# A change to a kernel

A Trainium2 kernel in Tile for eight cores. Each change is traced through the code before it is run; then its result is given, and at the end why.

## The inputs

From the reference program:

~~~python
kernel_name = 'mk_cond_resid_d2_seqx_r4_0ea8bd'
~~~

The reference program's inputs, by name, type and shape, before any split over the cores:

~~~text
x: bfloat16 [2, 1024, 256]
cond_1024: bfloat16 [2, 256]
L0_cond_gate_w: bfloat16 [768, 4]
L0_cond_gate_b: bfloat16 [4]
L0_cond_time_w: bfloat16 [256, 8]
L0_cond_time_b: bfloat16 [8]
L0_cond_ew1: bfloat16 [4, 256, 1024]
L0_cond_eb1: bfloat16 [4, 1024]
L0_cond_ew2: bfloat16 [4, 1024, 256]
L0_cond_eb2: bfloat16 [4, 256]
L0_cond_sw1: bfloat16 [256, 1024]
L0_cond_sb1: bfloat16 [1024]
L0_cond_sw2: bfloat16 [1024, 256]
L0_cond_sb2: bfloat16 [256]
L1_cond_weight: bfloat16 [1, 256, 256, 1]
~~~

## The kernel

This version passes the check below.

~~~python
import concourse.bass as bass
import concourse.tile as tile
from concourse import mybir
from concourse.libnrt import PhysicalAddress, get_dma_mask_from_physical, logical_to_physical_core_id
from concourse.masks import make_identity
F32 = mybir.dt.float32
BF16 = mybir.dt.bfloat16
U32 = mybir.dt.uint32
I32 = mybir.dt.int32
ALU = mybir.AluOpType
ACTF = mybir.ActivationFunctionType
AX = mybir.AxisListType
ET = mybir.EngineType
def input_shard_spec():
    return {"x": ("core_a", None, None), "cond_1024": ("core_a", None)}
def compute(tc, v):
    nc = tc.nc
    sb, ps, res, ident, ti, i4i = v["sb"], v["ps"], v["res"], v["ident"], v["ti"], v["i4i"]
    x, cond, lw = v["x"], v["cond"], v["lw"]
    gw, gb, tw, tb = v["gw"], v["gb"], v["tw"], v["tb"]
    ew1, eb1, ew2, eb2 = v["ew1"], v["eb1"], v["ew2"], v["eb2"]
    sw1, sw2, b1s, b2s, yB, tgb = (v[n] for n in ("sw1", "sw2", "b1s", "b2s", "yB", "tgb"))
    eb1r = v["eb1r"]
    V, S, T, SP = nc.vector, nc.scalar, nc.tensor, nc.sync
    xs = sb.tile([128, 8, 256], BF16, name="xs")
    xt = x[0].rearrange("(p t) d -> p t d", t=8)
    thirds = ((0, 2), (256, 2), (512, 4))
    w1s = [sb.tile([128, 2, 128 * n], BF16, name=f"w1s{c}") for c, n in thirds]
    w2s = [sb.tile([128, n, 256], BF16, name=f"w2s{c}") for c, n in thirds]
    cT = sb.tile([128, 2], BF16, name="cT")
    twt = sb.tile([128, 2, 8], BF16, name="twt")
    gwt = sb.tile([128, 3, 2, 4], BF16, name="gwt")
    lwt = sb.tile([128, 2, 256], BF16, name="lwt")
    sw1v = sw1.rearrange("(k p) h -> p k h", p=128)
    warm = sb.tile([128, 16], F32, name="warm")
    V.memset(warm[:], 0.0)
    warm2 = sb.tile([128, 16], F32, name="warm2")
    S.activation(warm2[:], warm[:], ACTF.Gelu_apprx_tanh)
    S.dma_start(out=cT[:], in_=cond[0].rearrange("(p k) -> p k", k=2))
    SP.dma_start(out=xs[:, 0:4, :], in_=xt[:, 0:4, :])
    SP.dma_start(out=xs[:, 4:8, :], in_=xt[:, 4:8, :])
    S.dma_start(out=twt[:], in_=tw.rearrange("(p k) m -> p k m", k=2))
    SP.dma_start(out=gwt[:], in_=gw.rearrange("(c p k) e -> p c k e", c=3, k=2))
    for w, (c, n) in zip(w1s, thirds):
        SP.dma_start(out=w[:], in_=sw1v[:, :, c : c + 128 * n])
    for w, (c, n) in zip(w2s, thirds):
        SP.dma_start(out=w[:], in_=sw2[c : c + 128 * n, :].rearrange("(p j) d -> p j d", j=n))
    wz = sb.tile([128, 512], BF16, name="wz")
    V.memset(wz[:], 0.0)
    one1 = sb.tile([128, 1], F32, name="one1")
    V.memset(one1[:], 1.0)
    half1 = sb.tile([128, 1], F32, name="half1")
    V.memset(half1[:], 0.5)
    onesb = sb.tile([1, 128], BF16, name="onesb")
    V.memset(onesb[:], 1.0)
    twosb = sb.tile([128, 128], BF16, name="twosb")
    V.memset(twosb[:], 2.0)
    sc0 = sb.tile([128, 8], BF16, name="sc0")
    V.memset(sc0[:], 0.0)
    V.memset(sc0[0:1, 0:4], 1.0)
    rn = sb.tile([128, 3], F32, name="rn")
    V.memset(rn[:, 0:1], 0.5 / 1024.0)
    V.memset(rn[:, 1:3], 0.5 / 683.0)
    bc8 = sb.tile([128, 8], F32, name="bc8")
    V.memset(bc8[:], 0.0)
    V.memset(bc8[0:1, 4:8], -1.0e30)
    gr = sb.tile([128, 8], F32, name="gr")
    V.memset(gr[:], 0.0)
    ind = sb.tile([128, 8, 4], BF16, name="ind")
    V.memset(ind[:], 1.0)
    hlf = sb.tile([128, 2], F32, name="hlf")
    V.memset(hlf[:], -0.5)
    pid_v = V.partition_id()
    lt = sb.tile([128, 8], F32, name="lt")
    V.tensor_scalar(lt[:], ti[:], 341.0, None, op0=ALU.is_lt)
    V.scalar_tensor_tensor(
        ind[:, :, 1], ti[:], 682.0, lt[:], op0=ALU.is_ge, op1=ALU.add
    )
    V.tensor_scalar(ind[:, :, 2], ti[:], 341.0, None, op0=ALU.is_ge)
    i4 = sb.tile([1, 4], F32, name="i4")
    V.tensor_copy(i4[:], i4i[:])
    wps = ps.tile([128, 512], F32, name="wps0", tag="h", bufs=4)
    for _ in range(6):
        T.matmul(wps[:], lhsT=wz[:, 0:128], rhs=wz[:], start=True, stop=True)
    sps = [ps.tile([128, 3], F32, name=f"sps{k}", tag="m", bufs=2) for k in range(2)]
    mps = ps.tile([128, 8], F32, name="mps", tag="y", bufs=2)
    xo = sb.tile([128, 2, 256], BF16, name="xo")
    xT = sb.tile([128, 2, 256], BF16, name="xT")
    xsv = xs[:].rearrange("p (s q) d -> p s q d", s=2)
    def own(s):
        V.tensor_copy(xo[:, s, :].unsqueeze(1), xsv[:, s, bass.ds(pid_v % 4, 1), :])
    def sums(s):
        for k in range(2):
            for t in range(4 * s, 4 * s + 4):
                T.matmul(
                    sps[k][:], lhsT=xs[:, t, k::2], rhs=ind[:, t, 0:3],
                    start=(t == 0), stop=(t == 7),
                )
    def xpose(s):
        xTp = ps.tile([128, 2, 128], BF16, name=f"xTp{s}", tag="h", bufs=4)
        for k in range(2):
            T.transpose(xTp[:, k, :], xo[:, s, k * 128 : (k + 1) * 128], ident[:])
        S.activation(xT[:, :, s * 128 : (s + 1) * 128], xTp[:], ACTF.Copy)
    th = sb.tile([128, 2], F32, name="th")
    S.activation(th[:], cT[:], ACTF.Tanh, scale=0.5)
    sl = sb.tile([128, 2], F32, name="sl")
    slh = sb.tile([128, 2], BF16, name="slh")
    sll = sb.tile([128, 2], BF16, name="sll")
    gwn = sb.tile([128, 4, 2, 3], F32, name="gwn")
    gp = sb.tile([128, 4, 7], F32, name="gp")
    gr0 = sb.tile([128, 4], F32, name="gr0")
    V.memset(gp[:], 0.0)
    class Mlp:
        def __init__(self, w1, w2, b1, groups, name):
            self.b1, self.name = b1, name
            self.h = sb.tile([128, 8, 256], BF16, name=f"h{name}")
            self.w1s = [
                w1(c, 128 * n)[:, :, j::n] for c, n in groups for j in range(n)
            ]
            self.w2s = [w2(c, n)[:, j, :] for c, n in groups for j in range(n)]
        def first(self, o, i, tok):
            for k in range(2):
                T.matmul(
                    o, lhsT=self.w1s[i][:, k, :], rhs=xT[:, k, tok],
                    start=(k == 0), stop=(k == 1),
                )
        def gelu(self, hp, i, tok=slice(0, 256)):
            S.activation(
                self.h[:, i, tok], hp, ACTF.Gelu_apprx_tanh, bias=self.b1[:, i : i + 1]
            )
        def up(self, js):
            hp = ps.tile([128, 2, 256], F32, name=f"hp{self.name}{js[0]}", tag="h", bufs=4)
            for u, i in enumerate(js):
                self.first(hp[:, u, :], i, slice(0, 256))
            for u, i in enumerate(js):
                self.gelu(hp[:, u, :], i)
        def down(self, cols=slice(0, 256), tag="y", bufs=2, js=range(8), y=None):
            y = y or [
                ps.tile([128, 512], F32, name=f"y{self.name}{s}{cols.start}", tag=tag, bufs=bufs)
                for s in range(2)
            ]
            w = cols.stop - cols.start
            for i in js:
                for s in range(2):
                    T.matmul(
                        y[s][:, 0:w],
                        lhsT=self.h[:, i, s * 128 : (s + 1) * 128],
                        rhs=self.w2s[i][:, cols],
                        start=(i == 0),
                        stop=(i == 7),
                    )
            return y
    w1sd, w2sd = ({c: t for (c, _), t in zip(thirds, w)} for w in (w1s, w2s))
    msh = Mlp(lambda c, w: w1sd[c][:], lambda c, n: w2sd[c][:], b1s, thirds, "s")
    own(0)
    sums(0)
    xpose(0)
    V.scalar_tensor_tensor(sl[:], th[:], 1.0, cT[:], op0=ALU.add, op1=ALU.mult)
    V.scalar_tensor_tensor(slh[:], th[:], 1.0, cT[:], op0=ALU.add, op1=ALU.mult)
    V.tensor_sub(sll[:], sl[:], slh[:])
    own(1)
    sums(1)
    T.matmul(mps[:], lhsT=twosb[:], rhs=sc0[:], start=True, stop=False)
    T.matmul(mps[:], lhsT=twosb[:], rhs=tgb[:, 0:8], start=False, stop=False)
    for part in (slh, sll):
        for k in range(2):
            T.matmul(
                mps[:], lhsT=part[:, k : k + 1].broadcast_to([128, 128]), rhs=twt[:, k, :],
                start=False, stop=(part is sll and k == 1),
            )
    xpose(1)
    hp = [ps.tile([128, 2, 128], F32, name=f"hps{s}", tag="h", bufs=4) for s in range(2)]
    tok = [slice(128 * s, 128 * s + 128) for s in range(2)]
    for i in range(2):
        msh.first(hp[0][:, i, :], i, tok[0])
    for i in range(2):
        msh.gelu(hp[0][:, i, :], i, tok[0])
    V.tensor_scalar(gp[0:1, :, 6], tgb[0:1, 8:12], 0.5, None, op0=ALU.mult)
    V.tensor_tensor(
        gwn[:], gwt[:].rearrange("p c k e -> p e k c"),
        rn[:].unsqueeze(1).unsqueeze(2).broadcast_to([128, 4, 2, 3]), op=ALU.mult,
    )
    for k in range(2):
        V.tensor_tensor(
            gp[:, :, 3 * k : 3 * k + 3], sps[k][:].unsqueeze(1).broadcast_to([128, 4, 3]),
            gwn[:, :, k, :], op=ALU.mult,
        )
    V.tensor_reduce(gr0[:], gp[:], axis=AX.X, op=ALU.add)
    V.tensor_copy(bc8[0:1, 0:4], mps[0:1, 4:8])
    V.tensor_mul(gr[:, 0:4], gr0[:], mps[:, 0:4])
    lg = ps.tile([1, 8], F32, name="lg", tag="y", bufs=2)
    T.matmul(lg[:], lhsT=half1[:], rhs=bc8[:], start=True, stop=False)
    T.matmul(lg[:], lhsT=one1[:], rhs=gr[:], start=False, stop=True)
    mx8 = sb.tile([1, 8], F32, name="mx8")
    ix8 = sb.tile([1, 8], U32, name="ix8")
    V.max(out=mx8[:], in_=lg[:])
    V.max_index(out=ix8[:], in_max=mx8[:], in_values=lg[:])
    _, eids = nc.values_load_multi_w_load_instructions(
        ix8[0:1, 0:2], engines=[ET.SP, ET.Pool], min_val=0, max_val=3,
        skip_runtime_bounds_check_because=(
            "max_index over four finite logits and four columns of -1e30 that no top-2 can reach"
        ),
    )
    ew1v = ew1.rearrange("e (k p) h -> p e k h", p=128)
    ew2v = ew2.rearrange("e (i p) d -> p e i d", p=128)
    we = []
    for n, cuts in enumerate(((0, 256, 512, 1024), (0, 512, 1024))):
        w1 = [
            (lo, hi, sb.tile([128, 2, hi - lo], BF16, name=f"w1e{n}{lo}"))
            for lo, hi in zip(cuts, cuts[1:])
        ]
        w2 = [sb.tile([128, 4, 256], BF16, name=f"w2e{n}{f}") for f in range(2)]
        b1 = sb.tile([128, 8], BF16, name=f"b1e{n}")
        b2 = sb.tile([128, 256], BF16, name=f"b2e{n}")
        we.append((w1, w2, b1, b2))
    sel = [bass.ds(e, 1) for e in eids]
    def load_w2(n, f, parts):
        for lo in range(0, 4, 4 // parts):
            hi = lo + 4 // parts
            SP.dma_start(
                out=we[n][1][f][:, lo:hi, :].unsqueeze(1),
                in_=ew2v[:, sel[n], 4 * f + lo : 4 * f + hi, :],
            )
    def expert(n):
        w1, w2, b1, _ = we[n]
        def up(c, width):
            for lo, hi, w in w1:
                if lo <= c < hi:
                    return w[:, :, c - lo : c - lo + width]
        return Mlp(
            up, lambda c, _: w2[c // 512][:, c // 128 % 4 :, :], b1,
            [(128 * i, 1) for i in range(8)], f"e{n}",
        )
    def load_w1(n, pieces):
        for lo, hi, w in we[n][0][pieces]:
            SP.dma_start(out=w[:].unsqueeze(1), in_=ew1v[:, sel[n], :, lo:hi])
    load_w1(0, slice(0, 3))
    load_w1(1, slice(0, 1))
    SP.dma_start(out=lwt[:], in_=lw[0].rearrange("(p s) i one -> p s (i one)", s=2))
    load_w1(1, slice(1, 2))
    load_w2(0, 0, 1)
    load_w2(0, 1, 1)
    for n, e in enumerate(sel):
        SP.dma_start(out=we[n][3][:], in_=eb2[e, :].broadcast_to([128, 256]))
    load_w2(1, 0, 1)
    load_w2(1, 1, 2)
    nm = sb.tile([1, 1], F32, name="nm")
    V.tensor_scalar(nm[:], mx8[:, 0:1], -0.5, None, op0=ALU.mult)
    for i in range(2):
        msh.first(hp[1][:, i, :], i, tok[1])
    for i in range(2):
        msh.gelu(hp[1][:, i, :], i, tok[1])
    msh.up([2, 3])
    msh.up([4, 5])
    bT = sb.tile([128, 4, 8], BF16, name="bT")
    msh.up([6, 7])
    tt = sb.tile([1, 4], F32, name="tt")
    S.activation(tt[:], mx8[:, 0:4], ACTF.Tanh, bias=nm[:], scale=0.5)
    ixf = sb.tile([1, 2], F32, name="ixf")
    V.tensor_copy(ixf[:], ix8[:, 0:2])
    V.transpose(bT[:].rearrange("p e i -> p (e i)"), eb1r[:])
    for n in range(2):
        nc.gpsimd.tensor_copy(we[n][2][:].unsqueeze(1), bT[:, sel[n], :])
    mq = sb.tile([128, 2, 4], F32, name="mq")
    V.tensor_copy(
        mq[:].unsqueeze(2),
        ind[:].rearrange("p (s q) e -> p s q e", s=2)[:, :, bass.ds(pid_v % 4, 1), :],
    )
    acc = sb.tile([128, 2, 256], F32, name="acc")
    V.tensor_tensor(
        acc[:], xo[:], b2s[:].unsqueeze(1).broadcast_to([128, 2, 256]), op=ALU.add
    )
    w0 = sb.tile([128, 2, 256], F32, name="w0")
    wy = sb.tile([128, 2, 256], BF16, name="wy")
    ssq = sb.tile([128, 2], F32, name="ssq")
    junk = sb.tile([128, 2, 256], F32, name="junk")
    dn = sb.tile([128, 2], F32, name="dn")
    den = sb.tile([1, 4], F32, name="den")
    ex = sb.tile([1, 4], F32, name="ex")
    sm = sb.tile([1, 1], F32, name="sm")
    s2 = sb.tile([1, 1], F32, name="s2")
    wk = sb.tile([1, 2], F32, name="wk")
    oh = sb.tile([1, 2, 4], F32, name="oh")
    ohh = sb.tile([1, 8], BF16, name="ohh")
    ohl = sb.tile([1, 8], BF16, name="ohl")
    def square(s):
        V.scalar_tensor_tensor(
            junk[:, s, :], w0[:, s, :], 1.0, w0[:, s, :],
            op0=ALU.mult, op1=ALU.mult, accum_out=ssq[:, s : s + 1],
        )
    def raw(s):
        V.scalar_tensor_tensor(
            w0[:, s, :], lwt[:, s, :], 1.0 / 16.0, yB[:], op0=ALU.mult, op1=ALU.mult
        )
    m0, m1 = expert(0), expert(1)
    ysh = msh.down(js=range(7))
    m0.up([0, 1])
    msh.down(js=[7], y=ysh)
    def plus(s):
        V.tensor_add(acc[:, s, :], ysh[s][:, 0:256], acc[:, s, :])
    V.tensor_scalar(den[:], tt[:], -1.0, 1.0, op0=ALU.mult, op1=ALU.add)
    V.reciprocal(den[:], den[:])
    V.scalar_tensor_tensor(ex[:], tt[:], 1.0, den[:], op0=ALU.add, op1=ALU.mult)
    plus(0)
    V.tensor_reduce(sm[:], ex[:], axis=AX.X, op=ALU.add)
    V.tensor_add(s2[:], ex[:, 0:1], ex[:, 1:2])
    V.scalar_tensor_tensor(s2[:], sm[:], 1.0e-8, s2[:], op0=ALU.mult, op1=ALU.add)
    V.reciprocal(s2[:], s2[:])
    plus(1)
    V.tensor_scalar(wk[:], ex[:, 0:2], s2[:], None, op0=ALU.mult)
    for n in range(2):
        V.tensor_scalar(
            oh[:, n, :], i4[:], ixf[:, n : n + 1], wk[:, n : n + 1],
            op0=ALU.is_equal, op1=ALU.mult,
        )
    raw(0)
    V.tensor_copy(ohh[:], oh[:].rearrange("p n e -> p (n e)"))
    raw(1)
    V.tensor_sub(ohl[:], oh[:].rearrange("p n e -> p (n e)"), ohh[:])
    square(0)
    square(1)
    V.tensor_scalar(ssq[:], ssq[:], 1.0e-8, None, op0=ALU.add)
    nc.gpsimd.tensor_tensor(dn[:], ssq[:], hlf[:], op=ALU.pow)
    for jj in range(1, 4):
        m0.up([2 * jj, 2 * jj + 1])
    m1.up([0, 1])
    m1.up([2, 3])
    m1.up([4, 5])
    ohp = ps.tile([128, 8], F32, name="ohp", tag="m", bufs=2)
    T.matmul(ohp[:], lhsT=onesb[:], rhs=ohh[:], start=True, stop=False)
    T.matmul(ohp[:], lhsT=onesb[:], rhs=ohl[:], start=False, stop=True)
    ck = sb.tile([128, 2, 2], F32, name="ck")
    om = sb.tile([128, 2, 2, 4], F32, name="om")
    for n in range(2):
        V.tensor_tensor(
            om[:, n], mq[:], ohp[:, 4 * n : 4 * n + 4].unsqueeze(1).broadcast_to([128, 2, 4]),
            op=ALU.mult,
        )
    V.tensor_reduce(ck[:], om[:], axis=AX.X, op=ALU.add)
    m1.up([6, 7])
    for s in range(2):
        V.tensor_scalar(wy[:, s, :], w0[:, s, :], dn[:, s : s + 1], None, op0=ALU.mult)
    for n in range(2):
        for s in range(2):
            V.scalar_tensor_tensor(
                acc[:, s, :], we[n][3][:], ck[:, n, s : s + 1], acc[:, s, :],
                op0=ALU.mult, op1=ALU.add,
            )
    y0 = m0.down(js=range(6))
    wT = [sb.tile([128, 2, 128], BF16, name=f"wT{s}") for s in range(2)]
    def flip(s, tag, bufs, copy):
        p = ps.tile([128, 2, 128], BF16, name=f"wTp{s}", tag=tag, bufs=bufs)
        for k in range(2):
            T.transpose(p[:, k, :], wy[:, s, k::2], ident[:])
        copy(wT[s][:], p[:])
    flip(0, "m", 2, V.tensor_copy)
    m0.down(js=range(6, 8), y=y0)
    for s in range(2):
        V.scalar_tensor_tensor(
            acc[:, s, :], y0[s][:, 0:256], ck[:, 0, s : s + 1], acc[:, s, :],
            op0=ALU.mult, op1=ALU.add,
        )
    x1 = sb.tile([128, 2, 256], BF16, name="x1")
    ca, cb = slice(0, 192), slice(192, 256)
    def combine(cols, y, s):
        V.scalar_tensor_tensor(
            x1[:, s, cols], y[s][:, 0 : cols.stop - cols.start], ck[:, 1, s : s + 1],
            acc[:, s, cols], op0=ALU.mult, op1=ALU.add,
        )
    def second(o, s, parts, start=True, stop=True):
        mms = []
        for k, rows in parts:
            mms.append((wT[s][:, k, :], rows))
            if k == s == 1:
                mms.append((ident[:], rows))
        for i, (lhsT, rows) in enumerate(mms):
            T.matmul(o, lhsT=lhsT, rhs=rows, start=(start and i == 0),
                     stop=(stop and i == len(mms) - 1))
    def residual(o, s, cols):
        if s == 0:
            V.tensor_tensor(res[0][:, cols], o, x1[:, 0, cols], op=ALU.add)
        else:
            S.activation(res[1][:, cols], o, ACTF.Copy)
    na, nb = 192, 64
    accb = sb.tile([128, 256], BF16, name="accb")
    V.tensor_copy(accb[:], acc[:, 1, :])
    z1 = sb.tile([128, 256], BF16, name="z1")
    def last(cols, y):
        combine(cols, y, 0)
        S.activation(
            z1[:, cols], y[1][:, 0 : cols.stop - cols.start], ACTF.Copy, scale=ck[:, 1, 1:2]
        )
    last(ca, m1.down(ca, "h", 4))
    yb = m1.down(cb, "h", 4)
    op = [ps.tile([128, 512], F32, name=f"op{s}a", tag="m", bufs=2) for s in range(2)]
    opb = [ps.tile([128, 512], F32, name=f"op{s}b", tag="y", bufs=2) for s in range(2)]
    last(cb, yb)
    def rest(s, cols):
        return [(1, z1[:, cols]), (0, x1[:, 0, cols])]
    second(op[0][:, 0:na], 0, [(1, accb[:, ca])], stop=False)
    second(opb[0][:, 0:nb], 0, [(1, accb[:, cb])], stop=False)
    second(op[0][:, 0:na], 0, rest(0, ca), start=False)
    residual(op[0][:, 0:na], 0, ca)
    flip(1, "h", 4, lambda o, i: S.activation(o, i, ACTF.Copy))
    second(opb[0][:, 0:nb], 0, rest(0, cb), start=False)
    residual(opb[0][:, 0:nb], 0, cb)
    second(op[1][:, 0:na], 1, [(1, accb[:, ca])] + rest(1, ca))
    second(opb[1][:, 0:nb], 1, [(1, accb[:, cb])] + rest(1, cb))
    for cols, o, n in ((ca, op, na), (cb, opb, nb)):
        residual(o[1][:, 0:n], 1, cols)
def kernel(tc: tile.TileContext, ins: dict, outs: list) -> None:
    nc = tc.nc
    x = ins["x"]
    cond = ins["cond_1024"]
    gw, gb = ins["L0_cond_gate_w"], ins["L0_cond_gate_b"]
    tw, tb = ins["L0_cond_time_w"], ins["L0_cond_time_b"]
    ew1, eb1 = ins["L0_cond_ew1"], ins["L0_cond_eb1"]
    ew2, eb2 = ins["L0_cond_ew2"], ins["L0_cond_eb2"]
    sw1, sb1 = ins["L0_cond_sw1"], ins["L0_cond_sb1"]
    sw2, sb2 = ins["L0_cond_sw2"], ins["L0_cond_sb2"]
    lw = ins["L1_cond_weight"]
    out = outs[0]
    with (
        tc.sbuf_pool(name="sb", bufs=1) as sb,
        tc.psum_pool(name="ps", bufs=1) as ps,
        nc.allow_non_contiguous_dma(reason="small operand layouts"),
        tc.manual_schedule(),
    ):
        big = sb.tile([128, 2, 8, 256], BF16, name="big")
        res = [sb.tile([128, 256], BF16, name=f"res{s}") for s in range(2)]
        ti = sb.tile([128, 8], I32, name="ti")
        nc.gpsimd.iota(ti[:], [[1, 8]], base=0, channel_multiplier=8)
        i4i = sb.tile([1, 4], I32, name="i4i")
        nc.gpsimd.iota(i4i[:], [[1, 4]], base=0, channel_multiplier=0)
        ident = sb.tile([128, 128], BF16, name="ident")
        make_identity(nc, ident[:])
        tgb = sb.tile([128, 16], BF16, name="tgb")
        nc.vector.memset(tgb[:], 0.0)
        nc.gpsimd.dma_start(out=tgb[0:1, 0:8], in_=tb[:].unsqueeze(0))
        nc.gpsimd.dma_start(out=tgb[0:1, 8:12], in_=gb[:].unsqueeze(0))
        b1s = sb.tile([128, 8], BF16, name="b1s")
        nc.gpsimd.dma_start(
            out=b1s[:, 0:4].rearrange("p (g j) -> p g j", g=2),
            in_=sb1[0:512].rearrange("(g p j) -> p g j", g=2, j=2),
        )
        nc.gpsimd.dma_start(out=b1s[:, 4:8], in_=sb1[512:1024].rearrange("(p j) -> p j", j=4))
        eb1r = sb.tile([128, 32], BF16, name="eb1r")
        nc.gpsimd.dma_start(
            out=eb1r[:], in_=eb1.rearrange("e (i k c) -> k (e i) c", k=4, c=32)
        )
        b2s = sb.tile([128, 256], BF16, name="b2s")
        nc.gpsimd.dma_start(out=b2s[:], in_=sb2[:].unsqueeze(0).broadcast_to([128, 256]))
        yB = sb.tile([128, 256], BF16, name="yB")
        nc.gpsimd.dma_start(out=yB[:], in_=cond[:, :].broadcast_to([128, 256]))
        with tc.collective(
            replica_groups=[list(range(8))], shared_outs=[big[:]], sems=7
        ) as cc:
            compute(tc, locals())
            oview = out.rearrange("b (p t) d -> p b t d", t=8)
            sp, act = nc.sync, nc.scalar
            stores = (
                (sp, 0, (1, 2)), (sp, 1, (0, 1, 2)), (sp, 0, (3, 5)), (act, 1, (3, 4)),
                (sp, 1, (5, 6)), (act, 0, (6, 7)), (sp, 1, (7,)),
            )
            for arm in tc.SwitchCoreId([ET.Pool, ET.SP, ET.Activation], n=128):
                rank = arm.logical % 8
                root = PhysicalAddress.from_phys(
                    logical_to_physical_core_id(arm.logical - rank, arm.node_id_4),
                    node_id=arm.node_id_4,
                )
                b, q = divmod(rank, 4)
                if rank:
                    mask = get_dma_mask_from_physical(arm.pa.phys, root.phys)
                    for s in range(2):
                        slot = 4 * s + q
                        (sem,) = (
                            c for c, (_, sb_, ts) in zip(cc.sems, stores) if sb_ == b and slot in ts
                        )
                        cc.remote_dma(
                            big[:, b, slot, :], res[s][:], remote_sem=sem,
                            pid=root.pnc, routing_id=root.rid, dma_engine_mask=mask,
                        )
                else:
                    cc.wait_entry_barrier(synchronizes=[])
                    for s, eng in enumerate((nc.sync, nc.gpsimd)):
                        eng.dma_start(out=oview[:, 0, 4 * s, :], in_=res[s][:])
                    for sem, (eng, b, ts) in zip(cc.sems, stores):
                        inc = 0
                        for t in ts:
                            peer = PhysicalAddress.from_phys(
                                logical_to_physical_core_id(
                                    arm.logical + 4 * b + t % 4, arm.node_id_4
                                ),
                                node_id=arm.node_id_4,
                            )
                            m = get_dma_mask_from_physical(peer.phys, root.phys)
                            inc += bin(m).count("1")
                        t = slice(ts[0], ts[-1] + 1, ts[1] - ts[0] if len(ts) > 1 else 1)
                        cc.wait_inc(sem, inc, acquire=[big[:, b, t, :]])
                        eng.dma_start(out=oview[:, b, t, :], in_=big[:, b, t, :])
~~~

## The check

Each version is built for the chip and then run in the instruction-level simulator with its race detector on. The run must end, and the outputs must be finite and agree with the reference within bounds. A version can fail by a data race, a semaphore race, a deadlock, NaN or inf, wrong values, a read of memory that it has not written, or a refusal by the build. The simulator fills memory that was never written with NaN and refuses most reads of bytes that still belong to an earlier tile. Tile gives a tile its slot at its first write; tiles of one tag take their slots in the order in which the code first writes them, while other ready work may be reordered; a deadlock over slots is found when the kernel is built.

## Change 1, to the kernel above

~~~diff
--- before.py
+++ after.py
@@ -58,9 +58,6 @@
     sc0 = sb.tile([128, 8], BF16, name="sc0")
     V.memset(sc0[:], 0.0)
     V.memset(sc0[0:1, 0:4], 1.0)
-    rn = sb.tile([128, 3], F32, name="rn")
-    V.memset(rn[:, 0:1], 0.5 / 1024.0)
-    V.memset(rn[:, 1:3], 0.5 / 683.0)
     bc8 = sb.tile([128, 8], F32, name="bc8")
     V.memset(bc8[:], 0.0)
     V.memset(bc8[0:1, 4:8], -1.0e30)
@@ -82,7 +79,7 @@
     wps = ps.tile([128, 512], F32, name="wps0", tag="h", bufs=4)
     for _ in range(6):
         T.matmul(wps[:], lhsT=wz[:, 0:128], rhs=wz[:], start=True, stop=True)
-    sps = [ps.tile([128, 3], F32, name=f"sps{k}", tag="m", bufs=2) for k in range(2)]
+    sps = ps.tile([128, 2, 3], F32, name="sps", tag="m", bufs=2)
     mps = ps.tile([128, 8], F32, name="mps", tag="y", bufs=2)
     xo = sb.tile([128, 2, 256], BF16, name="xo")
     xT = sb.tile([128, 2, 256], BF16, name="xT")
@@ -90,10 +87,10 @@
     def own(s):
         V.tensor_copy(xo[:, s, :].unsqueeze(1), xsv[:, s, bass.ds(pid_v % 4, 1), :])
     def sums(s):
-        for k in range(2):
-            for t in range(4 * s, 4 * s + 4):
+        for t in range(4 * s, 4 * s + 4):
+            for k in range(2):
                 T.matmul(
-                    sps[k][:], lhsT=xs[:, t, k::2], rhs=ind[:, t, 0:3],
+                    sps[:, k, :], lhsT=xs[:, t, k::2], rhs=ind[:, t, 0:3],
                     start=(t == 0), stop=(t == 7),
                 )
     def xpose(s):
@@ -106,7 +103,7 @@
     sl = sb.tile([128, 2], F32, name="sl")
     slh = sb.tile([128, 2], BF16, name="slh")
     sll = sb.tile([128, 2], BF16, name="sll")
-    gwn = sb.tile([128, 4, 2, 3], F32, name="gwn")
+    gwn = sb.tile([1, 1], F32, name="gwn")
     gp = sb.tile([128, 4, 7], F32, name="gp")
     gr0 = sb.tile([128, 4], F32, name="gr0")
     V.memset(gp[:], 0.0)
@@ -176,14 +173,14 @@
     for i in range(2):
         msh.gelu(hp[0][:, i, :], i, tok[0])
     V.tensor_scalar(gp[0:1, :, 6], tgb[0:1, 8:12], 0.5, None, op0=ALU.mult)
-    V.tensor_tensor(
-        gwn[:], gwt[:].rearrange("p c k e -> p e k c"),
-        rn[:].unsqueeze(1).unsqueeze(2).broadcast_to([128, 4, 2, 3]), op=ALU.mult,
-    )
-    for k in range(2):
-        V.tensor_tensor(
-            gp[:, :, 3 * k : 3 * k + 3], sps[k][:].unsqueeze(1).broadcast_to([128, 4, 3]),
-            gwn[:, :, k, :], op=ALU.mult,
+    V.tensor_copy(gwn[:], gwt[0:1, 0, 0, 0:1])
+    for lo, n, count in ((0, 1, 1024.0), (1, 2, 683.0)):
+        V.scalar_tensor_tensor(
+            gp[:, :, 2 * lo : 2 * lo + 2 * n].rearrange("p e (k c) -> p e k c", c=n),
+            sps[:, :, lo : lo + n].unsqueeze(1).broadcast_to([128, 4, 2, n]),
+            0.5 / count,
+            gwt[:, lo : lo + n].rearrange("p c k e -> p e k c"),
+            op0=ALU.mult, op1=ALU.mult,
         )
     V.tensor_reduce(gr0[:], gp[:], axis=AX.X, op=ALU.add)
     V.tensor_copy(bc8[0:1, 0:4], mps[0:1, 4:8])
~~~

### Trace

1. The diff, hunk by hunk.
 - (a) `rn` [128, 3] F32 and its two memsets go.
 - (b) `sps` changes from two PSUM tiles [128, 3] to one tile [128, 2, 3], tag "m", bufs=2.
 - (c) In `sums`, `t` becomes the outer loop and `k` the inner, writing `sps[:, k, :]`. The flags stay `start=(t == 0), stop=(t == 7)`.
 - (d) `gwn` shrinks to [1, 1].
 - (e) The `tensor_tensor` with `rn` and the two products become one `tensor_copy` into `gwn` and two `scalar_tensor_tensor` instructions that write `gp` in a new column order.

2. Hunk (a). Does anything still read `rn`? Its only reader was `rn[:].unsqueeze(1)...` in the removed `tensor_tensor`. The constants return as `0.5 / count`, with 1024 for window 0 and 683 for windows 1 and 2, which are the same numbers. Nothing is left dangling.

3. Hunk (b), slots of tag "m". Earlier writers in order were sps0, sps1, ohp, wTp0, op0a, op1a over two slots. Now they are sps in slot 0, ohp in slot 1, wTp0 in slot 0, op0a in slot 1 and op1a in slot 0. wTp0 needs the readers of sps finished. These are the two products into `gp`, issued long before `flip(0, ...)`. op0a needs the `om` products that read ohp, and these come before `m1.down`. op1a needs wTp0's copy, which is in `flip(0, "m", 2, V.tensor_copy)`. Every awaited reader stands earlier in the code than its new writer, so no slot cycle forms.

4. Hunk (b), bank layout. One tile holds 2*3 F32 = 24 bytes per partition. `sps[:, 0, :]` is bytes 0 to 11 and `sps[:, 1, :]` is bytes 12 to 23. Both lie in one 2 KiB bank, and both outputs cover all 128 partitions, hence all four quadrants. Before, `sps0` and `sps1` were separate tiles in separate banks.

5. Hunk (c): do two accumulation groups now stand open in one bank? The Trainium skill's PSUM page states that a matmul with `first_mm` clears the written-bits of the whole 2 KiB bank in the quadrants it writes, and that a later matmul without it overwrites where the bit is clear. Matmuls land in program order on TensorE. By hand, with A = columns 0-2 (k=0) and B = columns 3-5 (k=1):
 - t=0, k=0, start: all bits clear, A = P(0,0), bits of A set.
 - t=0, k=1, start: all bits of the bank clear, A's included. B = P(0,1), bits of B set. A keeps its data with its bits clear.
 - t=1, k=0, no start: A's bits are clear, so A = P(1,0) by overwrite. P(0,0) is lost. Bits of A set.
 - t=1, k=1, no start: B's bits are set, so B = P(0,1) + P(1,1).
 - t=4, first of `sums(1)`: A adds, B adds. No `start` is true there.
 - t=7: A = sum of P(t,0) over t = 1..7; B = sum over t = 0..7.

6. Does some line restore P(0,0) or keep the bits? Between the two t=0 matmuls nothing else is issued, and `start=(t == 0)` is true for both k. VectorE writes could not set the bits, and there is none into `sps`. So the even columns of `xs` (`k::2` with k=0) lose token t=0 of each partition: 128 of the 1024 tokens. The result is finite, as every element of A was written by the t=1 matmul. No never-written byte is read, so no NaN arises here.

7. Contrast with `up`, which also puts several groups in one bank: `first` runs k=0 then k=1 for one `i` before the next `start`. There each group has ended when the next clears the bits. `sums` now interleaves instead, so that safety does not carry over.

8. Hunk (e), shapes. First trip, lo=0, n=1: out `gp[:, :, 0:2]` as [128, 4, 2, 1], in0 `sps[:, :, 0:1]` broadcast to [128, 4, 2, 1], in1 `gwt[:, 0:1]` as [128, 4, 2, 1]. Second trip, lo=1, n=2: out `gp[:, :, 2:6]` as [128, 4, 2, 2], in0 from `sps[:, :, 1:3]`, in1 `gwt[:, 1:3]`. Columns 0-1 and 2-5 are disjoint, and column 6 holds the gate bias. `tensor_reduce` sums all seven, so the new order inside `gp` changes nothing.

9. Hunk (e), operand legality. Only in0 lies in PSUM, so the one-PSUM-input rule holds. All inputs start at partition 0. The second trip needs three free dims for in0 (steps 0, 3, 1) and for in1 (steps 1, 4, 8). The removed `tensor_tensor` carried a pattern of three free dims as well, but without an immediate. Whether `scalar_tensor_tensor` with an immediate holds three such patterns the Trainium skill does not say; the other printed uses have one free dim. This stays a residual chance of refusal.

10. Hunk (d)/(e), `tensor_copy(gwn[:], gwt[0:1, 0, 0, 0:1])`: [1, 1] to [1, 1], bf16 to F32, both in SBUF. It reads `gwt` after its DMA, and Tile orders that. `gwn` is not read again. The following products read `gwt` and `sps` as tracked tiles, so no unordered access appears, and no semaphore is written by hand here.

11. How far does the loss in step 5 travel? `gp` feeds `gr0`, then `gr` times `mps[:, 0:4]`, then `lg`. `max_index` on `lg` picks the experts loaded by `ew1v[:, sel[n], ...]`, and `mx8` sets the weights `ck`. A wrong mean over half of the feature columns shifts all four logits, so it changes weights and may swap an expert. If the conditioning term through `bc8` dominates the logits, the shift could stay inside the bounds. The printed lines do not give the input scales.

12. Weighing. The overwritten partial sum is certain on every schedule, as it follows from matmul order alone. It leads to finite wrong gate logits, and wrong values are the expected first failure. Behind it stand a refusal over the three-dim `scalar_tensor_tensor`, and a pass if the gate is insensitive to the lost tokens. Races, deadlock and unwritten reads are closed by steps 3, 6 and 10.

Verdict before the run: it gives wrong values (chance of passing: 21 in 100).

### Result

The version was refused by the build.

~~~text
AssertionError: scalar_tensor_tensor: in0 lowers to [[6, 128], [0, 4], [3, 2], [1, 2]], which has 3 free dimensions of more than one element; the compiler back end takes at most two besides the partition dimension (contiguous dimensions merge: slice or rearrange the operand so that they do, or issue one scalar_tensor_tensor per outer index) (the compiler back end: "ScalarTensorTensor instruction requires 2D or 3D inputs")
~~~

## Trying a fix

Step 9's open case: the trip with n = 2 gives `in0` the dims `[0, 4]`, `[3, 2]`, `[1, 2]`, one too many. One product per window can repair it. Step 5's fault waits behind it: `start=(t == 0)` must hold for the first matmul of `sps` only.

~~~diff
--- before.py
+++ after.py
@@ -92,5 +92,5 @@
                 T.matmul(
                     sps[:, k, :], lhsT=xs[:, t, k::2], rhs=ind[:, t, 0:3],
-                    start=(t == 0), stop=(t == 7),
+                    start=(t == 0 and k == 0), stop=(t == 7),
                 )
     def xpose(s):
@@ -175,10 +175,10 @@
     V.tensor_scalar(gp[0:1, :, 6], tgb[0:1, 8:12], 0.5, None, op0=ALU.mult)
     V.tensor_copy(gwn[:], gwt[0:1, 0, 0, 0:1])
-    for lo, n, count in ((0, 1, 1024.0), (1, 2, 683.0)):
+    for c, count in enumerate((1024.0, 683.0, 683.0)):
         V.scalar_tensor_tensor(
-            gp[:, :, 2 * lo : 2 * lo + 2 * n].rearrange("p e (k c) -> p e k c", c=n),
-            sps[:, :, lo : lo + n].unsqueeze(1).broadcast_to([128, 4, 2, n]),
+            gp[:, :, 2 * c : 2 * c + 2],
+            sps[:, :, c].unsqueeze(1).broadcast_to([128, 4, 2]),
             0.5 / count,
-            gwt[:, lo : lo + n].rearrange("p c k e -> p e k c"),
+            gwt[:, c].rearrange("p k e -> p e k"),
             op0=ALU.mult, op1=ALU.mult,
         )
~~~

Each product now has two free dimensions, 4 and 2, in all three tensors, and the three trips fill columns 0 to 5 of `gp` once. The one start clears the bank; the matmul for k = 1 at t = 0 then finds clear bits and overwrites, and every later one adds. The main risk is an objection to that matmul, which opens its columns without a start. Rounding moves slightly, which should matter little. Chance of passing: 86 in 100.

The patched version stopped with an error in the simulator.

~~~text
concourse.bass_interp.WorkerFailure: Worker process crashed during simulation: 1 (exit code 1), 2 (exit code 1), 3 (exit code 1), 4 (exit code 1), 5 (exit code 1), 6 (exit code 1), 7 (exit code 1), 8 (exit code 1)
Worker 1 raised RuntimeError: I-231: start=False matmul into sps_193 outside an open accumulation group in that PSUM bank (none started, already stopped, or the data belongs to another group): missing start=True?
(The other workers' errors are in this exception's `raised`, and on stderr.)
~~~

### A second try, on top of the first

The refused `scalar_tensor_tensor` is gone, and the patch to the flags fell short. The message names a `start=False` matmul into `sps` with no open group of its own. In the order of `sums`, the matmul with t = 0, k = 0 opens a group with its start; the next, with k = 1, writes columns 3 to 5 while that group is open in the bank. At t = 7 a second case stands: k = 0 carries `stop=True`, and k = 1 still adds after it. The message does not say which of the two it met. A second start would bring back the loss of step 5. What is needed is one group over all six columns, started once before the first sum and stopped once after the last. The zeros of `wz` can open and close it without altering a sum, keeping the one tile and the new loop order.

~~~diff
--- before.py
+++ after.py
@@ -92,5 +92,5 @@
                 T.matmul(
                     sps[:, k, :], lhsT=xs[:, t, k::2], rhs=ind[:, t, 0:3],
-                    start=(t == 0 and k == 0), stop=(t == 7),
+                    start=False, stop=False,
                 )
     def xpose(s):
@@ -151,4 +151,6 @@
     msh = Mlp(lambda c, w: w1sd[c][:], lambda c, n: w2sd[c][:], b1s, thirds, "s")
     own(0)
+    spsf = sps[:].rearrange("p k c -> p (k c)")
+    T.matmul(spsf, lhsT=wz[:, 0:128], rhs=wz[:, 0:6], start=True, stop=False)
     sums(0)
     xpose(0)
@@ -158,4 +160,5 @@
     own(1)
     sums(1)
+    T.matmul(spsf, lhsT=wz[:, 0:128], rhs=wz[:, 0:6], start=False, stop=True)
     T.matmul(mps[:], lhsT=twosb[:], rhs=sc0[:], start=True, stop=False)
     T.matmul(mps[:], lhsT=twosb[:], rhs=tgb[:, 0:8], start=False, stop=False)
~~~

The opening matmul sets the bits of all six columns over zeros, so the sixteen sums add and none clears another. The closing matmul adds zero and ends the group over the same columns before the products read them. The slot order of tag "m" stays the same. The remaining risk is that the check matches groups by exact region and objects to a sum over three of the six columns; a fault in the values seems less likely. Chance of passing: 84 in 100.

The patched version passed the check.

The run confirms the two-dimensional products and one zero-opened group over six columns; it was not run on a chip. The patch cures the refusal and the lost partial sum, giving up the merged window product (three instead of two) and adding two matmuls. "What is needed" claims too much: no run tested the closing hunk alone. "Fell short" holds for the check: on the chip, clear bits would make the k = 1 matmul overwrite. The sums of the first try would thus already be right on a chip, and the closing zero matmul of the second try only satisfies the simulator's check on groups. Putting `stop=True` on the last sum may be another place to mend.

## Why change 1 failed

By the build's message, `scalar_tensor_tensor` takes at most two unmerged free dimensions besides the partition; the in1 view `gwt[:, lo : lo + n].rearrange("p c k e -> p e k c")` broke that too. Before, three `tensor_tensor` instructions did this work. For the second fault, the PSUM rule of step 5 decides, and the simulator also wants each `start=False` matmul in `sums` inside an open group. Separate `sps` tiles in separate banks protected the sums.

On a chip. The build refuses this version, so no program exists and nothing reaches a chip.

The trace in hindsight. Step 9 went wrong. It correctly derived three free dimensions for both inputs, then left the operand limit as "a residual chance of refusal". It noted that the removed `tensor_tensor` carried three without an immediate, which settles nothing: that is a different instruction, and, as the step itself says, every other printed `scalar_tensor_tensor` has one free dimension. Knowing the per-instruction limit, the shape in the diff was enough.

Step 12 then ranked wrong values first, although a refusal comes before any run.

Steps 5 and 6 name a second fault, and by the Trainium skill's PSUM page that reasoning holds, but the flags of the diff were never run. The first try kept a start on the first matmul only, which by that page gives right sums on the chip, and the simulator refused it. The patched version opens one group over all six columns with a zero matmul, gives every matmul in `sums` `start=False` and closes the group with a second zero matmul.

To carry over. When a product is rewritten as `scalar_tensor_tensor`, lower each operand to steps and counts on every loop trip, merge contiguous dimensions, and check that at most two free dimensions above one element remain. Acceptance of three by a `tensor_tensor` does not carry over. When two interleaved sums in disjoint columns of the same quadrants move into one PSUM bank, let only the first matmul there carry a start. The simulator also wants `start=False` matmuls like these inside an open group in that PSUM bank; one start over all the columns passed here.
